# A change to a kernel

A Trainium2 kernel in raw Bass. Each change is traced through the code before it is run; then its result is given, and at the end why.

## The inputs

The reference program's inputs, by name, type and shape:

~~~text
L0_attn_x: float32 [8, 512, 256]
L0_attn_qw: float32 [256, 256]
L0_attn_qb: float32 [256]
L0_attn_kw: float32 [256, 256]
L0_attn_vw: float32 [256, 256]
L0_attn_vb: float32 [256]
L0_attn_ow: float32 [256, 256]
L0_attn_ob: float32 [256]
L0_attn_lna_w: float32 [256]
L0_attn_lnb_w: float32 [256]
L0_attn_lnc_w: float32 [16]
L0_attn_lnd_w: float32 [16]
L0_attn_lqw: float32 [16, 16]
L0_attn_lqb: float32 [16]
L0_attn_lkw: float32 [16, 16]
L0_attn_lkb: float32 [16]
L0_attn_lvw: float32 [16, 16]
L0_attn_lvb: float32 [16]
L0_ffn_router_weight: float32 [32, 256]
L0_ffn_router_bias: float32 [32]
L0_ffn_gate_w: float32 [32, 128, 256]
L0_ffn_up_w: float32 [32, 128, 256]
L0_ffn_down_w: float32 [32, 256, 128]
L0_ffn_shared_gate_w: float32 [256, 256]
L0_ffn_shared_up_w: float32 [256, 256]
L0_ffn_shared_down_w: float32 [256, 256]
~~~

## The kernel

This version passes the check below. Parts that the changes do not touch are left out, as marked.

~~~python
import itertools
from contextlib import ExitStack
import numpy as np
import concourse.bass as bass
from concourse import mybir
F32 = mybir.dt.float32
BF16 = mybir.dt.bfloat16
I32 = mybir.dt.int32
U16 = mybir.dt.uint16
U32 = mybir.dt.uint32
ALU = mybir.AluOpType
ACT = mybir.ActivationFunctionType
AX = mybir.AxisListType
P = 128
BATCH, CTX, D = 8, 512, 256
HEADS, HD = 16, 16
ROWS = 16
TOKENS = BATCH * CTX
TT = TOKENS // P
REST = (CTX - ROWS) // ROWS
E, I, TOPK = 32, 128, 4
GROUPS, GSIZE, TOPG = 4, 8, 2
PAIRS = TOKENS * TOPK
KC = D // P
EPS = 1e-5
MASKED = -1e30
ITERATIONS = 3
DIFF_LIMIT, DIFF_FACTOR = 0.01, 0.1
ROUTE_SCALE = 2.5
CAP = TOKENS + P
SPARE = E * CAP
CAP_TILES = CAP // P
USED_MOST = (PAIRS + E * (P - 1)) // P
GROUPS_OF_TILES = [(1, 5), (5, 9), (9, 17), (17, 25), (25, 32)]
PARTS = [(1, 9), (9, 17), (17, 32)]
HALVES = [(0, 16), (16, 32)]
OUT_GROUPS = [(0, 1), (1, 9), (9, 17), (17, 25), (25, 28), (28, 30), (30, 32)]
LOADS = 8
N_CONSTS = 31
MAGIC = float(0x5f3759df)
HUGE = 3e38
FIXED = 137
PART = 11
LATER = [(a, a + PART) for a in range(FIXED, USED_MOST, PART)]
assert LATER[-1][1] == USED_MOST
MOVES = 4
RING = MOVES * TOPK
NARROW = 26
def move_of(n):
    return n % MOVES if n < NARROW else MOVES // 2 + (n + 1) % (MOVES // 2)
MOVED = [[n for n in range(TT - 1) if move_of(n) == m] for m in range(MOVES)]
ROW = D + 1
EARLY = 32
assert EARLY <= (PARTS[1][1] - 1) * TOPK - E * (P - 1) // P
OUTS = 8
EIDS = 4
TABLE = 160
FIRST_LOADS = 4
SOON = 6
RANK_STEP = 2
STAGE_IN_LOOP = {0: 29, 2: 30, 3: 31}
ADD_IN_LOOP = {3: 13, 6: 14, 7: 15}
ATT_STEPS = 4 + 6 * ITERATIONS - 1 + 2
LOGIT_STEPS = [4 + 6 * it + 2 for it in range(ITERATIONS)]
ROOTS = [1, GROUPS_OF_TILES[0], 1, *GROUPS_OF_TILES[1:4]]
SHARED = TT // 2
FILL_PE = [
    "T0 T1 L0 T2 T3 L1 T4 L2 T5 T6 L3 L4 L5 T7 T8 L6 L7 T9 L8 T10 T11 L9 G0 U0 X0 L10 T12 T13 G1 L11 "
    "T14 T15 L12 U1 L13",
    "G2 T16 D0 T17 L14 L15 T18 U2 T19",
    "T20 L16 D1 T21 G3 U3",
    "L17 L18 T22 D2 T23 G4 L19 X1 L20",
    "L21 D3 L22 L23 U4 G5 T24",
    "T25 U5 L24 T26 G6 T27",
    "D4",
    "T28 U6 D5",
    "L25 L26",
    "T29 G7 L27 T30",
    "U7",
# ... lines 80 to 93 left out
FILL_ACT = [
# ... lines 95 to 122 left out
FILL_DVE = [
# ... lines 124 to 148 left out
assert len(FILL_PE) == len(FILL_ACT) == len(FILL_DVE) == ATT_STEPS + 1
def fill(table, step):
    return [(item[0], int(item[1:])) for item in table[step].split()]
LATE_TURNS = 16
LATE_LOGITS = D // E
TABLE_STEP = 13
KEPT_IN_XNT = 12
ROW_PARTS = [("ob", D), ("bias", E), ("lna", D), ("lnb", D), ("lqb", HD), ("lkb", HD), ("lvb", HD), ("lnc", HD),
             ("lnd", HD)]
FIRST_ROWS = D + E
ROW_AT = {}
for _name, _n in ROW_PARTS:
    ROW_AT[_name] = (sum(n for _, n in ROW_PARTS[:len(ROW_AT)]), _n)
ROW_LEN = sum(n for _, n in ROW_PARTS)
def wait_if(eng, sem, count):
    if count > 0:
        eng.wait_ge(sem, count)
def used_parts(eng, slots, part):
    for a, b in LATER:
        with eng.If(slots > a):
            part(a, b)
def build_program(nc, x, qkvo, gate_up, down, sh_gate_up, sh_down, router, rows, cols, local, out,
                  tokens_dram, pairs_dram):
    ctx = ExitStack()
    with ctx:
        def sb(name, shape, dt=F32):
            return ctx.enter_context(nc.sbuf_tensor(name, shape, dt))
        def sem(name):
            return ctx.enter_context(nc.semaphore(name))
        two_banks = [ctx.enter_context(nc.psum_tensor(f"two_banks{i}", [P, 2, 512], F32)) for i in range(4)]
# ... lines 179 to 184 left out
        slots_dram = nc.dram_tensor("slots_dram", (SPARE + P, ROW), F32).ap()
# ... lines 186 to 191 left out
        def by_expert(first, k):
            at = first + sum(spans[:k])
            return routed[:, at:at + spans[k]].rearrange("p (e t) -> p e t", e=E)
# ... lines 195 to 213 left out
        used = sb("used", [1, 4], I32)
        tables = sb("tables", [1, 2, TABLE], I32)
        chunk = sb("chunk", [P, 3, E + 1])
        blank_at = sb("blank_at", [1, E], I32)
        first_slot = sb("first_slot", [P, E])
        next_slot = sb("next_slot", [P, E])
        def row(name):
            a, n = ROW_AT[name]
            return row_sb[:, a:a + n]
# ... lines 223 to 225 left out
        def piece(k, n=1):
            return scratch[:, k * TT * E:(k + n) * TT * E]
# ... lines 228 to 231 left out
        def att(k, n=1):
            return scratch[:, 2 * TT * E + TT * E // 2 + k * D:2 * TT * E + TT * E // 2 + (k + n) * D]
        work_flat = work[:, :, :].rearrange("p m n -> p (m n)")
        def att_w(k, n=1):
            return work_flat[:, k * D:(k + n) * D]
        load4 = gu_w[:, 0:2 * LOADS].rearrange("p (s e) c i -> p s (e c i)", s=LOADS
                                               ).rearrange("p s (k d) -> p s k d", k=TOPK)
        small = sb("small", [P, 7, TT * GROUPS // 2])
        e_row = sb("e_row", [P, 9, E])
# ... lines 241 to 244 left out
        iota_u = sb("iota_u", [P, 2])
        ecol = sb("ecol", [P, 8])
        loopb = sb("loopb", [P, 26 * D])
        def lb(k, n=1):
            return loopb[:, k * D:(k + n) * D]
# ... lines 250 to 324 left out
        tables_ready = sem("tables_ready")
# ... lines 326 to 365 left out
        def y_ps(u):
            return bank[6 + u % 2][:, 0:D]
# ... lines 368 to 373 left out
        def _(sp):
            sp.dma_start(x_sb[:, 0, :], x[:, 0:ROWS, :]).then_inc(att_x_in, 16)
            sp.dma_start(row_sb[:, 0:FIRST_ROWS], rows[:, 0:FIRST_ROWS].to_broadcast([P, FIRST_ROWS])).then_inc(ob_in, 16)
            for g, (a, b) in enumerate(GROUPS_OF_TILES):
                sp.dma_start(x_sb[:, a:b, :].rearrange("p j d -> p (j d)"),
# ... lines 379 to 390 left out
            sp.dma_start(slots_dram[SPARE:SPARE + P, :], blank[:, :]).then_inc(spare_made, 16)
            sp.wait_ge(slots_ready, len(PARTS))
            for m in range(2):
                e = slice(8 * m, 8 * m + 8)
# ... lines 395 to 397 left out
            sp.dma_start(gu_w[:, 16:26], gate_up[:, 16:26]).then_inc(gu_in[1], 16)
            sp.wait_ge(norm_ready, len(GROUPS_OF_TILES) + 1)
            sp.dma_start(dn_w[:, 0:18], down[:, 0:18]).then_inc(dn_in[0], 16)
            sp.wait_ge(up_done, SHARED - 2)
# ... lines 402 to 404 left out
            blanks_at = {}
            def make_blank(e):
                if e == 0:
                    sp.wait_ge(blanks_known, 1)
                first = e // EIDS * EIDS
                if first not in blanks_at:
                    _, blanks_at[first] = nc.values_load_multi_w_load_instructions(
                        blank_at[0:1, first:first + EIDS], engines=(mybir.EngineType.SP,), min_val=0, max_val=SPARE - P,
                        skip_runtime_bounds_check_because="a slot of an expert that is followed by P or more rows of its own")
                sp.dma_start(slots_dram[bass.ds(blanks_at[first][e % EIDS], P), :], blank[:, :]).then_inc(blanked, 16)
            rows_at = {}
            def load_row(u):
                first = u // EIDS * EIDS
                if first not in rows_at:
                    _, rows_at[first] = nc.values_load_multi_w_load_instructions(
                        tables[0:1, 1, first:first + EIDS], engines=(mybir.EngineType.SP,), min_val=0,
                        max_val=SPARE, skip_runtime_bounds_check_because="clamped to the spare rows where the table is made")
                return rows_at[first][u % EIDS]
            def load_tile(u):
                if u < RING:
                    sp.wait_ge(moved[u], 16 * len(MOVED[u // TOPK]))
                else:
                    sp.wait_ge(x_turned, u - RING + 1)
                    sp.wait_ge(scattered[(u - RING) % OUTS], 16 * ((u - RING) // OUTS + 1))
                sp.dma_start(xg[:, u % RING, 0:ROW], slots_dram[bass.ds(load_row(u), P), :]).then_inc(xg_in[u % RING], 16)
            sp.wait_ge(tables_ready, 1)
            last = PARTS[1][1] - 2
            for n in range(last - MOVES + 1, last + 1):
                for k in range(TOPK):
                    sp.wait_ge(moved[move_of(n) * TOPK + k], 16 * (MOVED[move_of(n)].index(n) + 1))
            for u in range(FIXED):
                if u == FIRST_LOADS:
                    sp.wait_ge(up_done, SHARED)
                    sp.dma_start(gu_w[:, E - 2:], gate_up[:, E - 2:]).then_inc(gu_in[1], 16)
                if u == EARLY:
                    sp.wait_ge(moved_last, 16 * TOPK)
                    sp.wait_ge(blanked, 16 * E)
                    sp.wait_ge(tables_ready, 2)
                load_tile(u)
                if EARLY // 2 <= u < EARLY:
                    for e in range(2 * u - EARLY, 2 * u - EARLY + 2):
                        make_blank(e)
            for k in range(OUTS):
                sp.wait_ge(scattered[k], 16 * len(range(k, FIXED, OUTS)))
            def part(a, b):
                rows_at.clear()
                for u in range(a, b):
                    load_tile(u)
            slots = sp.value_load(used[0:1, 0:1], min_val=0, max_val=USED_MOST)
            used_parts(sp, slots, part)
            sp.wait_ge(parts_scattered, 1)
            def store(a, b):
                if a == 0:
                    sp.dma_start(out[:, 0:ROWS, :], x_sb[:, 0, :]).then_inc(stored, 16)
                else:
                    sp.dma_start(out_rest[:, :, (a - 1) * D:(b - 1) * D],
                                 x_sb[:, a:b, :].rearrange("p j d -> p (j d)")).then_inc(stored, 16)
            for n in range(TT):
                if n >= LOADS:
                    sp.wait_ge(tile_summed, n - LOADS + 1)
                sp.dma_start(load4[:, n % LOADS].rearrange("p k d -> p (k d)"), pair_tiles[:, n, :]
                             ).then_inc(pairs_in[n % LOADS], 16)
                for a, b in OUT_GROUPS:
                    if b == n - LOADS + 1:
                        store(a, b)
            for a, b in OUT_GROUPS:
                if b > TT - LOADS:
                    sp.wait_ge(tile_summed, b)
                    store(a, b)
            sp.wait_ge(stored, 16 * len(OUT_GROUPS))
        @block.gpsimd
        def _(pool):
            made = [0]
            def const(ins):
                made[0] += 1
                ins.then_inc(consts_made, 1)
                pool.wait_ge(consts_made, made[0])
# ... lines 482 to 486 left out
            def inverse_root(what):
                rstds[0] += 1
                pool.wait_ge(var_ready, rstds[0])
                a, b = (0, 1) if what == 1 else what
                pool.tensor_tensor(rstd[:, a:b], var_e[:, a:b], half[:, a:b], ALU.pow).then_inc(rstd_ready, 1)
# ... lines 492 to 499 left out
            pool.memset(blank[:, 0:D], 0.0).then_inc(blank_made, 1)
            pool.iota(blank[:, D:ROW].bitcast(I32), [[0, 1]], base=PAIRS, channel_multiplier=0).then_inc(blank_made, 1)
            inverse_root(ROOTS[0])
            const(pool.memset(batch_mask[:, :, :], 0.0))
# ... lines 504 to 528 left out
            def move(n):
                t = (n + 1) % TT
                if t == 0:
                    pool.wait_ge(slots_ready, len(PARTS) + 1)
                else:
                    pool.wait_ge(slots_ready, 1 + [a <= t < b for a, b in PARTS].index(True))
# ... lines 535 to 538 left out
                for k in range(TOPK):
                    r = move_of(n) * TOPK + k
                    at = t * TOPK + k
                    pool.indirect_dma_start(out=slots_dram,
                                            out_offset=bass.IndirectOffsetOnAxis(ap=slot_i[:, at:at + 1], axis=0),
                                            in_=xg[:, r, 0:ROW] if n < TT - 1 else xg_last[:, k, 0:ROW], in_offset=None
                                            ).then_inc(moved[r] if n < TT - 1 else moved_last, 16)
                    pool.memset(pause[:, n * TOPK + k:n * TOPK + k + 1], 0.0)
            def scatter(u):
                pool.wait_ge(y_ready, u + 1)
                pool.indirect_dma_start(out=pairs_dram,
                                        out_offset=bass.IndirectOffsetOnAxis(
                                            ap=xg[:, u % RING, D:ROW].bitcast(I32), axis=0),
                                        in_=yb[u % OUTS], in_offset=None, bounds_check=PAIRS - 1,
                                        oob_is_err=False).then_inc(scattered[u % OUTS], 16)
# ... lines 554 to 558 left out
            for u in range(SOON, FIXED):
                scatter(u)
            pool.wait_ge(tables_ready, 2)
            slots = pool.value_load(used[0:1, 0:1], min_val=0, max_val=USED_MOST)
            def part(a, b):
                for u in range(a, b):
                    scatter(u)
                for k in range(OUTS):
                    pool.wait_ge(scattered[k], 16 * len(range(k, b, OUTS)))
            used_parts(pool, slots, part)
            pool.sem_inc(parts_scattered, 1)
        @block.scalar
        def _(act):
# ... lines 572 to 586 left out
            def keep_turned(n):
                act.wait_ge(xn_turned, n + 1)
                act.activation(xnT[:, n], early_turn_ps[n], ACT.Copy).then_inc(xnT_ready, 1)
            def scores(a, b, ps):
                act.activation(sc3[:, a:b, :], ps.rearrange("p (t e) -> p t e", e=E), ACT.Sigmoid
                               ).then_inc(scores_done, 1)
            table_loads = [0]
            def load_table(function):
                at = table_loads[0]
                act.activation(table_out[:, at:at + 1], half[:, 0:1], function)
                table_loads[0] += 1
            def stage(n):
# ... lines 599 to 610 left out
                act.activation(rows_of[:, :, D:ROW].rearrange("p r a -> p (r a)").bitcast(I32),
                               pair_ids[:, t * TOPK:(t + 1) * TOPK], ACT.Copy).then_inc(staged, 1)
            def work(step):
                for kind, j in fill(FILL_ACT, step):
                    if kind == "T":
# ... lines 616 to 625 left out
                    elif kind == "C":
# ... lines 627 to 630 left out
                        else:
                            act.wait_ge(logits_done, b - 1 if j < len(PARTS) else TT)
                            scores(a, b, logit_0_ps if a == 0 else logit_ps[j][:, 0:(b - a) * E])
                    elif kind == "Z":
# ... lines 635 to 645 left out
                    elif kind == "E":
                        load_table(ACT.Exp)
                        act.wait_ge(att_exp, 2 * j + 1)
                        act.activation(prob, prob, ACT.Exp, scale=float(HD) ** -0.5).then_inc(att_exp, 1)
                        load_table(ACT.Silu)
            act.wait_ge(consts_made, 1)
            for step in range(ATT_STEPS):
                work(step)
                if step + 1 in LOGIT_STEPS:
                    act.wait_ge(att_pe, step + 1)
                    act.activation(at_T[:, :, :].rearrange("p c t -> p (c t)"), att_ps[1][:, 0:D], ACT.Copy
                                   ).then_inc(att_ready, 1)
                if step - 1 in LOGIT_STEPS:
                    act.wait_ge(att_pe, step + 1)
                    act.activation(probT[:, :, :].rearrange("p j t -> p (j t)"), att_ps[3][:, :], ACT.Copy
                                   ).then_inc(att_ready, 1)
            work(ATT_STEPS)
            def keep_x(u):
                act.wait_ge(x_turned, u + 1)
                if u >= 2:
                    act.wait_ge(gu_done, u - 1)
                act.activation(xT[:, u % 2], turn_ps[u % 2], ACT.Copy).then_inc(xT_ready, 1)
            def gate(u):
                act.wait_ge(gu_done, u + 1)
                wait_if(act, hid_ready, u - 1)
                act.activation(silu[:, u % 2, 0:I], bank[2 + u % 2][:, 0:I], ACT.Silu).then_inc(silu_done, 1)
            def keep_y(u):
                act.wait_ge(y_done, u + 1)
                wait_if(act, scattered[u % OUTS], 16 * (u // OUTS))
                act.activation(yb[u % OUTS], y_ps(u), ACT.Copy).then_inc(y_ready, 1)
            def part(a, b):
                keep_x(a)
                keep_x(a + 1)
                for u in range(a, b):
                    if u in STAGE_IN_LOOP:
                        stage(STAGE_IN_LOOP[u])
                    gate(u)
                    if u + 2 < b:
                        keep_x(u + 2)
                    if u > a + 1:
                        keep_y(u - 2)
                for u in range(b - 2, b):
                    keep_y(u)
            part(0, FIXED)
            act.wait_ge(tables_ready, 2)
            slots = act.value_load(used[0:1, 0:1], min_val=0, max_val=USED_MOST)
            used_parts(act, slots, part)
        @block.tensor
        def _(pe):
            pe.wait_ge(consts_made, 3)
            turned = [0]
            def turn(n):
                turned[0] = n + 1
                pe.wait_ge(xn_ready, n + 1)
                if n >= LATE_TURNS:
                    pe.wait_ge(xnT_ready, n)
                    wait_if(pe, logits_kept, (n - LATE_TURNS) // LATE_LOGITS)
                elif n >= 2:
                    pe.wait_ge(xnT_ready, n - 1)
                src = xn[:, n % 4, :] if n < TT - 1 else at_d
                for c in range(KC):
                    ins = pe.transpose(early_turn_ps[n][:, c, :], src[:, c * P:(c + 1) * P], ident[:, :])
                ins.then_inc(xn_turned, 1)
            def logits(n, o):
                pe.wait_ge(xnT_ready, n + 1)
                for c in range(KC):
                    ins = pe.matmul(o, xnT[:, n, c, :], rt_w[:, c, :], start=(c == 0), stop=(c == KC - 1),
                                    skip_group_check=True)
                ins.then_inc(logits_done, 1)
            def logits_of_tile(n):
                if n >= LATE_TURNS:
                    pe.wait_ge(xnT_ready, turned[0])
                if n == TT - 1:
                    logits(n, logit_0_ps)
                    return
                if n >= LATE_TURNS:
                    at = (n - LATE_TURNS) % LATE_LOGITS
                    logits(n, late_logit_ps[:, at * E:(at + 1) * E])
                    return
                part, at = [(k, n + 1 - a) for k, (a, b) in enumerate(PARTS) if a <= n + 1 < b][0]
                logits(n, logit_ps[part][:, at * E:(at + 1) * E])
# ... lines 727 to 741 left out
            def gate_or_up(i, weights, o):
                q, m = divmod(i, 2)
                for c in range(KC):
                    ins = pe.matmul(o, weights[:, m, c, :], xnT[:, 4 * q:4 * q + 4, c, :], start=(c == 0), stop=(c == KC - 1))
                return ins
            def work(step):
                for kind, j in fill(FILL_PE, step):
                    if kind == "T":
# ... lines 750 to 780 left out
            def turn_table(nth):
                pe.wait_ge(ecol_ready, nth)
                for c in range(2 * nth):
                    ins = pe.matmul(table_ps[:, c, :], ecol[:, c:c + 1], ident[:, :], start=True, stop=True)
                ins.then_inc(table_turned, 1)
            step = [0]
            def after_dve():
                work(step[0])
                step[0] += 1
                pe.wait_ge(att_ready, step[0])
            after_dve()
            pe.wait_ge(scores_done, 1)
# ... lines 793 to 867 left out
            work(ATT_STEPS)
            pe.wait_ge(tables_ready, 1)
            def turn_x(u):
                pe.wait_ge(xg_in[u % RING], 16 * (u // RING + 1))
                wait_if(pe, xT_ready, u - 1)
                for c in range(KC):
                    ins = pe.transpose(turn_ps[u % 2][:, c, :], xg[:, u % RING, c * P:(c + 1) * P], ident[:, :])
                ins.then_inc(x_turned, 1)
# ... lines 876 to 888 left out
            def turn_hid(u):
                pe.wait_ge(hid_ready, u + 1)
                wait_if(pe, hidT_ready, u - 1)
                pe.transpose(bank[4 + u % 2][:, 0:P], hid[:, u % 2, 0:I], ident[:, :]).then_inc(hid_turned, 1)
            def down_of(u, eid):
                pe.wait_ge(hidT_ready, u + 1)
                if u == 0:
                    pe.wait_ge(dn_in[0], 16)
                    pe.wait_ge(dn_in[1], 16)
                    pe.wait_ge(pair_kept, SHARED)
                elif u >= 2:
                    pe.wait_ge(y_ready, u - 1)
                w = dn_w[:, bass.ds(eid, 1), :].rearrange("p a d -> p (a d)")
                ins = pe.matmul(y_ps(u), hidT[:, u % 2, 0:P], w, start=True, stop=True)
                ins.then_inc(y_done, 1)
            def part(a, end):
                ids = {}
                def load_ids(u):
                    first = u // EIDS * EIDS
                    if first not in ids:
                        _, ids[first] = nc.values_load_multi_w_load_instructions(
                            tables[0:1, 0, first:first + EIDS], engines=(mybir.EngineType.PE,), min_val=0, max_val=E - 1,
                            skip_runtime_bounds_check_because="clamped to E - 1 where the table is made")
                def eid(u):
                    return ids[u // EIDS * EIDS][u % EIDS]
                load_ids(a)
                turn_x(a)
                load_ids(a + 1)
                turn_x(a + 1)
                for u in range(a, end):
                    gate_up_of(u, eid(u))
                    if u == TABLE_STEP:
                        turn_table(2)
                    if u == RANK_STEP + 1:
                        pe.wait_ge(blanks_known, 1)
                    if u > a:
                        turn_hid(u - 1)
                    if u > a + 1:
                        down_of(u - 2, eid(u - 2))
                    if u == RANK_STEP:
                        rank(len(PARTS))
                    elif u == TABLE_STEP:
                        pe.wait_ge(tables_ready, 2)
                    if u + 2 < end:
                        load_ids(u + 2)
                        turn_x(u + 2)
                turn_hid(end - 1)
                down_of(end - 2, eid(end - 2))
                down_of(end - 1, eid(end - 1))
# ... lines 938 to 941 left out
        def _(dve):
            done = [0]
            def seq(ins):
                done[0] += 1
                ins.then_inc(dve_seq, 1)
                dve.wait_ge(dve_seq, done[0])
            roots = [0]
            def root():
                roots[0] += 1
                dve.wait_ge(rstd_ready, roots[0])
            def ask_root(a, b):
                dve.tensor_scalar(var_e[:, a:b], mv[:, a:b, 1:2].rearrange("p t a -> p (t a)"), EPS, None, ALU.add
                                  ).then_inc(var_ready, 1)
            def shifts(a, b):
                root()
                dve.scalar_tensor_tensor(shift[:, a:b], mv[:, a:b, 0:1].rearrange("p t a -> p (t a)"), -1.0,
                                         rstd[:, a:b], ALU.mult, ALU.mult).then_inc(norm_ready, 1)
            def add_bias(g):
                a, b = GROUPS_OF_TILES[g]
                dve.wait_ge(x_in[g], 16)
                seq(dve.tensor_tensor(x_sb[:, a:b, :], x_sb[:, a:b, :],
                                      row("ob").unsqueeze(1).to_broadcast([P, b - a, D]), ALU.add))
            def moments(g):
                a, b = GROUPS_OF_TILES[g]
                for t in range(a, b):
                    ins = dve.bn_stats(stats[:, t, :], x_sb[:, t, :])
                seq(ins)
                for t in range(a, b):
                    ins = dve.bn_aggr(mv[:, t, :], stats[:, t, :])
                seq(ins)
            def statistics(g):
                add_bias(g)
                if g:
                    shifts(*GROUPS_OF_TILES[g - 1])
                moments(g)
                ask_root(*GROUPS_OF_TILES[g])
            def newton(dst, what, tmp):
                seq(dve.tensor_scalar(dst.bitcast(I32), what.bitcast(I32), 1, None, ALU.logical_shift_right))
                seq(dve.tensor_scalar(dst.bitcast(I32), dst.bitcast(I32), -1.0, MAGIC, ALU.mult, ALU.add))
                for _ in range(3):
                    seq(dve.scalar_tensor_tensor(tmp, dst, -0.5, dst, ALU.mult, ALU.mult))
                    seq(dve.tensor_tensor(tmp, tmp, what, ALU.mult))
                    ins = seq(dve.scalar_tensor_tensor(dst, tmp, 1.5, dst, ALU.add, ALU.mult))
            def chosen(a, b, nth, work):
                n = b - a
                TG = n * GROUPS
# ... lines 988 to 1007 left out
                def groups(k):
                    return small[:, k, 0:TG].rearrange("p (t g) -> p t g", g=GROUPS)
# ... lines 1010 to 1035 left out
                if a == 0:
                    dve.tensor_scalar(hot_0[:, :], masked[:, 0, :], -HUGE, None, ALU.is_equal).then_inc(hot_ready, 1)
                else:
                    k = nth - 1
                    if k:
                        dve.tensor_copy(hot[k][:, :, 0], prefix[k - 1][:, :, spans[k - 1] // E - 1])
                    seq(dve.tensor_scalar(hot[k][:, :, 1:], masked.rearrange("p t e -> p e t"), -HUGE, None, ALU.is_equal))
                    dve.tensor_tensor_scan(prefix[k].rearrange("p e t -> p (e t)"), resets[k].rearrange("p e t -> p (e t)"),
                                           hot[k].rearrange("p e t -> p (e t)"), 0.0, ALU.mult, ALU.add
                                           ).then_inc(hot_ready, 1)
                yield
            def slots_of(a, b, nth, counts, start, chosen_of):
                n = b - a
                placed_ab = placed3[:, a:b]
                dve.wait_ge(rank_done, nth)
                seq(dve.tensor_tensor(placed_ab, counts.rearrange("p (t e) -> p t e", e=E),
                                      start[:, :].unsqueeze(1).to_broadcast([P, n, E]), ALU.add))
                seq(dve.tensor_tensor(placed_ab, chosen_of, placed_ab, ALU.mult))
                yield
                for t in range(a, b):
                    ins = dve.max(top8[:, t, :], placed3[:, t, :])
                seq(ins)
                dve.tensor_scalar(slot_i[:, a * TOPK:b * TOPK].rearrange("p (t k) -> p t k", k=TOPK), top8[:, a:b, 0:TOPK],
                                  -1.0, None, ALU.add).then_inc(slots_ready, 1)
                yield
            passed2 = e_row[:, 5:9, :].rearrange("p k e -> p (k e)")
            placed = sel
            placed3 = placed.rearrange("p (t e) -> p t e", e=E)
            pieces = [itertools.chain(chosen(*PARTS[k], k + 1, early_work), slots_of(*PARTS[k], k + 1, rank_ps[k], first_slot,
                                                                                   hot[k][:, :, 1:].rearrange("p e t -> p t e")))
                      for k in range(len(PARTS))]
            pieces.append(itertools.chain(chosen(0, 1, len(PARTS) + 1, late_work),
                                          slots_of(0, 1, len(PARTS) + 1, rank_ps[-1], next_slot,
                                                   hot_0[:, :].unsqueeze(1))))
            def next_of(part):
                next(pieces[part])
            def know_next():
                seq(dve.tensor_tensor(next_slot[:, :], total_ps, first_slot[:, :], ALU.add))
            total, number, counts, ends, step = (e_row[:, k, :] for k in range(5))
            number = number.bitcast(I32)
            before, taken = chunk[:, 0, :], chunk[:, 1, :]
            def passed_by(columns):
                n = len(columns)
                passed, steps = (e_row[:, 5, :], e_row[:, 6, :]) if n == 1 else (passed2[:, 0:E * n], passed2[:, E * n:2 * E * n])
                passed = passed.rearrange("p (c e) -> p c e", e=E)
                steps = steps.rearrange("p (c e) -> p c e", e=E)
                for c in columns:
                    ins = dve.tensor_tensor(passed[:, c, :], ends, iota_u[:, c:c + 1].to_broadcast([P, E]), ALU.is_le)
                seq(ins)
                seq(dve.tensor_tensor(steps, passed, step.unsqueeze(1).to_broadcast([P, n, E]), ALU.mult))
                dve.tensor_reduce(ecol[:, 4:4 + n], passed, AX.X, ALU.add)
                seq(dve.tensor_reduce(ecol[:, 6:6 + n], steps, AX.X, ALU.add))
                seq(dve.tensor_scalar(ecol[:, 0:n], ecol[:, 4:4 + n], float(E - 1), None, ALU.min))
            def early_counts():
                seq(dve.tensor_copy(number, early_total_ps))
                seq(dve.tensor_scalar(number, number, 7, None, ALU.logical_shift_right))
                seq(dve.tensor_copy(counts, number))
            def early_table():
                seq(dve.tensor_tensor_scan(ends, chunk[:, 2, 0:E], counts, 0.0, ALU.add, ALU.add))
                seq(dve.tensor_scalar(step, counts, -1.0, float(CAP_TILES), ALU.mult, ALU.add))
                seq(dve.tensor_scalar(before[:, 1:], ends, float(EARLY), None, ALU.min))
                seq(dve.tensor_tensor(taken[:, 0:E], before[:, 1:], before[:, 0:E], ALU.subtract))
                passed_by([0])
                seq(dve.tensor_tensor(ecol[:, 1:2], ecol[:, 6:7], iota_u[:, 0:1], ALU.add))
                dve.tensor_scalar(ecol[:, 1:2], ecol[:, 1:2], float(SPARE // P), None, ALU.min).then_inc(ecol_ready, 1)
            def keep_early_table():
                dve.wait_ge(table_turned, 1)
                dve.tensor_copy(tables[0:1, 0, 0:EARLY], table_ps[:, 0, 0:EARLY])
                dve.tensor_scalar(tables[0:1, 1, 0:EARLY], table_ps[:, 1, 0:EARLY], float(P), None, ALU.mult
                                  ).then_inc(tables_ready, 1)
            def late_table():
                seq(dve.tensor_tensor(total, last_total_ps, next_slot[:, :], ALU.add))
                dve.tensor_scalar(blank_at[0:1, :], total[0:1, :], -1.0, None, ALU.add).then_inc(blanks_known, 1)
                yield
                seq(dve.scalar_tensor_tensor(number, total, float(P - 1), first_slot[:, :], ALU.add, ALU.subtract))
                seq(dve.tensor_scalar(number, number, 7, None, ALU.logical_shift_right))
                seq(dve.tensor_copy(counts, number))
                seq(dve.tensor_tensor_scan(ends, chunk[:, 2, 0:E], counts, 0.0, ALU.add, ALU.add))
                yield
                seq(dve.tensor_copy(used[0:1, 0:1], ends[0:1, E - 1:E]))
                seq(dve.scalar_tensor_tensor(step, counts, -1.0, taken[:, 1:], ALU.mult, ALU.add))
                seq(dve.tensor_scalar(step, step, float(CAP_TILES), None, ALU.add))
                seq(dve.scalar_tensor_tensor(ends, ends, float(EARLY), before[:, 1:], ALU.add, ALU.subtract))
                yield
                passed_by([0, 1])
                yield
                seq(dve.scalar_tensor_tensor(ecol[:, 2:4], ecol[:, 6:8], taken[:, 0:1], iota_u[:, :], ALU.add, ALU.add))
                dve.tensor_scalar(ecol[:, 2:4], ecol[:, 2:4], -float(EARLY), float(SPARE // P), ALU.add, ALU.min
                                  ).then_inc(ecol_ready, 1)
            def keep_late_table():
                dve.wait_ge(table_turned, 2)
                late = TABLE - P
                dve.tensor_copy(tables[0:1, 0, EARLY:P], table_ps[:, 0, EARLY:])
                dve.tensor_copy(tables[0:1, 0, P:], table_ps[:, 1, 0:late])
                dve.tensor_scalar(tables[0:1, 1, EARLY:P], table_ps[:, 2, EARLY:], float(P), None, ALU.mult)
                dve.tensor_scalar(tables[0:1, 1, P:], table_ps[:, 3, 0:late], float(P), None, ALU.mult
                                  ).then_inc(tables_ready, 1)
            pes, exps, ahead = [0], [0], [0]
            def to_pe(ins):
                ins.then_inc(att_ready, 1)
            taken_of = [0] * len(pieces)
            def statistic(k):
                a, b = GROUPS_OF_TILES[3 + k // 3]
                if k in (0, 3):
                    add_bias(3 + k // 3)
                elif k in (1, 4):
# ... lines 1142 to 1144 left out
                elif k == 2:
                    shifts(a, b)
                else:
                    seq(dve.tensor_scalar(var_e[:, a:b], mv[:, a:b, 1:2].rearrange("p t a -> p (t a)"), EPS, None, ALU.add))
                    newton(rstd[:, a:b], var_e[:, a:b], half_root[:, 0:b - a])
                    dve.scalar_tensor_tensor(shift[:, a:b], mv[:, a:b, 0:1].rearrange("p t a -> p (t a)"), -1.0,
                                             rstd[:, a:b], ALU.mult, ALU.mult).then_inc(norm_ready, 1)
            def prepare(k):
                if k == 0:
                    centre = hst[:, 5, 0:4]
                    biases = row_sb[:, ROW_AT["lqb"][0]:ROW_AT["lqb"][0] + 2 * HD].rearrange("p (m d) -> p m d", m=2)
                    for i, what in enumerate((local_sb[:, 0:2, :], biases)):
                        mean = centre[:, 2 * i:2 * i + 2]
                        seq(dve.tensor_reduce(mean, what, AX.X, ALU.add))
                        seq(dve.tensor_scalar(mean, mean, 1.0 / HD, None, ALU.mult))
                        seq(dve.tensor_tensor(what, what, mean.unsqueeze(2).to_broadcast([P, 2, HD]), ALU.subtract))
                elif k == 1:
                    for m in range(3):
# ... lines 1163 to 1167 left out
            def add_pair(j):
                dve.wait_ge(pair_kept, j + 1)
                dve.wait_ge(staged, 2 * (2 * j + 2))
                if j < SHARED - 1:
                    x_of = x_sb[:, 2 * j + 1:2 * j + 3, :].rearrange("p t d -> p (t d)")
                    dve.tensor_tensor(x_of, x_of, pair_kept_in[j], ALU.add).then_inc(pair_added, 1)
                else:
                    dve.tensor_tensor(x_sb[:, TT - 1, :], x_sb[:, TT - 1, :], pair_kept_in[j][:, 0:D], ALU.add)
                    seq(dve.tensor_tensor(x_sb[:, 0, :], x_sb[:, 0, :], pair_kept_in[j][:, D:], ALU.add))
                    dve.sem_inc(pair_added, 1)
            def work(step):
                for kind, j in fill(FILL_DVE, step):
                    if kind == "N":
# ... lines 1181 to 1202 left out
            def from_pe():
                pes[0] += 1
                for step in range(ahead[0], pes[0]):
                    work(step)
                ahead[0] = pes[0]
                dve.wait_ge(att_pe, pes[0])
            def while_exp():
                work(pes[0])
                ahead[0] = pes[0] + 1
            def by_scalar():
                pes[0] += 1
            dve.wait_ge(att_x_in, 16)
            x0 = x_sb[:, 0, :]
            def ask_centre(src):
                seq(dve.bn_stats(stats[:, 0, :], src))
                seq(dve.bn_aggr(mv[:, 0, :], stats[:, 0, :]))
                ask_root(0, 1)
            def centre_row(dst, src):
                root()
                seq(dve.tensor_scalar(dst, src, mv[:, 0, 0:1], rstd[:, 0:1], ALU.subtract, ALU.mult))
# ... lines 1223 to 1248 left out
            def heads(ap):
                return ap.rearrange("p (h d) -> p h d", d=HD)
            def per_head(ap):
                return ap.unsqueeze(2).to_broadcast([P, HEADS, HD])
            def per_dim(ap):
                return ap.unsqueeze(1).to_broadcast([P, HEADS, HD])
            def head_roots():
                seq(dve.tensor_tensor(at_d, at_c, at_c, ALU.mult))
                seq(dve.tensor_reduce(hst[:, 0, :], heads(at_d), AX.X, ALU.add))
                seq(dve.tensor_scalar(hst[:, 2, :], hst[:, 0, :], 1.0 / HD, EPS, ALU.mult, ALU.add))
                newton(hst[:, 3, :], hst[:, 2, :], hst[:, 6, :])
            def head_norm(dst, ps, bias, weight):
                seq(dve.tensor_tensor(heads(at_c), heads(ps), per_dim(row(bias)), ALU.add))
                head_roots()
                seq(dve.tensor_tensor(heads(at_c), heads(at_c), per_head(hst[:, 3, :]), ALU.mult))
                return dve.tensor_tensor(heads(dst), heads(at_c), per_dim(row(weight)), ALU.mult)
# ... lines 1265 to 1277 left out
            def per_row(ap):
                return ap.unsqueeze(2).to_broadcast([P, HEADS, 32])
            def difference():
                seq(dve.tensor_tensor(at_b, att_out[:, 1, :], att_out[:, 0, :], ALU.subtract))
                dve.tensor_reduce(dsum[:, 0:1], at_b, AX.X, ALU.add, apply_absolute_value=True
                                  ).then_inc(diff_ready, 1)
            def decide():
                dve.wait_ge(diff_summed, 1)
                seq(dve.tensor_scalar(dsum[:, 1:2], diff_ps, 1.0 / (TOKENS * D), None, ALU.mult))
                seq(dve.tensor_scalar(dsum[:, 2:3], dsum[:, 1:2], DIFF_FACTOR, DIFF_LIMIT, ALU.mult, ALU.add))
                seq(dve.tensor_tensor(dsum[:, 3:4], dsum[:, 1:2], dsum[:, 2:3], ALU.is_lt))
                seq(dve.tensor_copy(stop_i[:, :], dsum[:, 3:4]))
            for it in range(ITERATIONS):
# ... lines 1291 to 1304 left out
                exps[0] += 2
                dve.tensor_tensor(prob3, prob3, per_row(hst[:, 0, :]), ALU.subtract).then_inc(att_exp, 1)
                while_exp()
                dve.wait_ge(att_exp, exps[0])
# ... lines 1309 to 1335 left out
            work(ATT_STEPS)
            sum4 = small[:, 6, 0:TT]
            def weights(part):
                h, part = divmod(part, 3 * TOPK + 2)
                a, b = HALVES[h]
                k, op = divmod(part, 3)
                if k < TOPK and op == 0:
                    seq(dve.tensor_tensor(tmp3[:, a:b], placed3[:, a:b], top8[:, a:b, k:k + 1].to_broadcast([P, b - a, E]),
                                          ALU.is_equal))
                elif k < TOPK and op == 1:
                    seq(dve.tensor_tensor(tmp3[:, a:b], tmp3[:, a:b], sc3[:, a:b], ALU.mult))
                elif k < TOPK:
                    seq(dve.tensor_reduce(wts[:, a:b, k:k + 1], tmp3[:, a:b], AX.X, ALU.add))
                elif op == 0:
                    seq(dve.tensor_reduce(sum4[:, a:b], wts[:, a:b, :], AX.X, ALU.add))
                    seq(dve.tensor_scalar(sum4[:, a:b], sum4[:, a:b], 1e-20, None, ALU.add))
                else:
                    seq(dve.reciprocal(sum4[:, a:b], sum4[:, a:b]))
                    seq(dve.tensor_scalar(sum4[:, a:b], sum4[:, a:b], ROUTE_SCALE, None, ALU.mult))
                    seq(dve.tensor_tensor(wts[:, a:b, :], wts[:, a:b, :],
                                          sum4[:, a:b].unsqueeze(2).to_broadcast([P, b - a, TOPK]), ALU.mult))
            def hidden(u):
                dve.wait_ge(silu_done, u + 1)
                wait_if(dve, hid_turned, u - 1)
                dve.tensor_tensor(hid[:, u % 2, 0:I], silu[:, u % 2, 0:I], bank[2 + u % 2][:, I:2 * I], ALU.mult
                                  ).then_inc(hid_ready, 1)
            def keep_hid(u):
                dve.wait_ge(hid_turned, u + 1)
                wait_if(dve, y_done, u - 1)
                dve.tensor_copy(hidT[:, u % 2, 0:P], bank[4 + u % 2][:, 0:P]).then_inc(hidT_ready, 1)
            def part(a, end):
                late = late_table()
                for u in range(a, end):
                    if u == RANK_STEP + 1:
                        next_of(3)
                        next_of(3)
                    if RANK_STEP + 1 <= u <= RANK_STEP + 5:
                        next(late, None)
                    if u == TABLE_STEP:
                        keep_late_table()
                    if u in ADD_IN_LOOP:
                        add_pair(ADD_IN_LOOP[u])
                    hidden(u)
                    if u > a:
                        keep_hid(u - 1)
                    if 14 <= u < 14 + 2 * (3 * TOPK + 2):
                        weights(u - 14)
                keep_hid(end - 1)
            part(0, FIXED)
            slots = dve.value_load(used[0:1, 0:1], min_val=0, max_val=USED_MOST)
            used_parts(dve, slots, part)
            for n in range(0, TT, 2):
                for k in range(TOPK):
                    for i, m in enumerate((n, n + 1)):
                        if k == 0:
                            dve.wait_ge(pairs_in[m % LOADS], 16 * (m // LOADS + 1))
                        else:
                            dve.wait_ge(added, n * (TOPK - 1) + 2 * (k - 1) + i + 1)
                        ins = dve.scalar_tensor_tensor(x_sb[:, m, :], load4[:, m % LOADS, k, :],
                                                       wts[:, m, k:k + 1], x_sb[:, m, :], ALU.mult, ALU.add)
                        if k < TOPK - 1:
                            ins.then_inc(added, 1)
                        else:
                            ins.then_inc(tile_summed, 1)
def kernel(**inputs):
# ... lines 1401 to 1403 left out
    def chunked(w):
        w = w.reshape(*w.shape[:-2], -1, P, w.shape[-1])
        return np.ascontiguousarray(np.moveaxis(w, -2, 0))
# ... lines 1407 to 1410 left out
    arrays = {
# ... lines 1412 to 1420 left out
        "in_local": np.ascontiguousarray(
            np.stack([np.tile(a[n].T, (P // HD, 1)) for n in ("lqw", "lkw", "lvw")], axis=1)),
    }
    nc = bacc.Bacc("TRN2", target_bir_lowering=False, num_devices=1)
    args = [nc.dram_tensor(n, v.shape, mybir.dt.from_np(v.dtype), kind="ExternalInput").ap()
            for n, v in arrays.items()]
    out = nc.dram_tensor("out", (BATCH, CTX, D), F32, kind="ExternalOutput").ap()
    tokens_dram = nc.dram_tensor("tokens_dram", (TOKENS, D), F32).ap()
    pairs_dram = nc.dram_tensor("pairs_dram", (PAIRS, D), F32).ap()
# ... lines 1430 to 1433 left out
~~~

## The check

Each version is built for the chip and then run in the instruction-level simulator with its race detector on. The run must end, and the outputs must be finite and agree with the reference within bounds. A version can fail by a data race, a semaphore race, a deadlock, NaN or inf, wrong values, a read of memory that it has not written, or a refusal by the build. The simulator fills memory that was never written with NaN and refuses most reads of bytes that still belong to an earlier tile. The race detector takes semaphore waits and drains, with what follows from them, as order. Queue order serves between TensorE's matmuls and transposes, except in the row-tile case below; on another engine it does not order a compute instruction's write after an earlier compute instruction's read, whatever the distance. It also counts as data races, when nothing orders them, two engines on one PSUM bank and 32-partition quadrant, reads included; two matmuls from different row tiles of one tiling mode into one bank and quadrant; and two Pool instructions in which different Q7 cores both read or both write the same 16 partitions, the cores being counted from each operand's start partition. A wait on an engine's compute instruction covers its earlier compute instructions. Most reads of SBUF or PSUM bytes last written under another tensor's name are refused, padding included.

## Change 1, to the kernel above

~~~diff
--- before.py
+++ after.py
@@ -55,6 +55,9 @@
 OUTS = 8
 EIDS = 4
 TABLE = 160
+FULL_LEAST = -(-(PAIRS - E * (P - 1)) // P)
+BLANK_FROM, BLANK_EVERY = 34, 2
+assert EARLY < BLANK_FROM and BLANK_FROM + BLANK_EVERY * (E - 1) < FULL_LEAST
 FIRST_LOADS = 4
 SOON = 6
 RANK_STEP = 2
@@ -438,12 +441,13 @@
                     sp.dma_start(gu_w[:, E - 2:], gate_up[:, E - 2:]).then_inc(gu_in[1], 16)
                 if u == EARLY:
                     sp.wait_ge(moved_last, 16 * TOPK)
+                    sp.wait_ge(tables_ready, 2)
+                if u == FULL_LEAST:
                     sp.wait_ge(blanked, 16 * E)
-                    sp.wait_ge(tables_ready, 2)
                 load_tile(u)
-                if EARLY // 2 <= u < EARLY:
-                    for e in range(2 * u - EARLY, 2 * u - EARLY + 2):
-                        make_blank(e)
+                e, rest = divmod(u - BLANK_FROM, BLANK_EVERY)
+                if 0 <= e < E and rest == 0:
+                    make_blank(e)
             for k in range(OUTS):
                 sp.wait_ge(scattered[k], 16 * len(range(k, FIXED, OUTS)))
             def part(a, b):
@@ -1074,18 +1078,13 @@
             total, number, counts, ends, step = (e_row[:, k, :] for k in range(5))
             number = number.bitcast(I32)
             before, taken = chunk[:, 0, :], chunk[:, 1, :]
-            def passed_by(columns):
-                n = len(columns)
-                passed, steps = (e_row[:, 5, :], e_row[:, 6, :]) if n == 1 else (passed2[:, 0:E * n], passed2[:, E * n:2 * E * n])
-                passed = passed.rearrange("p (c e) -> p c e", e=E)
-                steps = steps.rearrange("p (c e) -> p c e", e=E)
-                for c in columns:
-                    ins = dve.tensor_tensor(passed[:, c, :], ends, iota_u[:, c:c + 1].to_broadcast([P, E]), ALU.is_le)
-                seq(ins)
-                seq(dve.tensor_tensor(steps, passed, step.unsqueeze(1).to_broadcast([P, n, E]), ALU.mult))
-                dve.tensor_reduce(ecol[:, 4:4 + n], passed, AX.X, ALU.add)
-                seq(dve.tensor_reduce(ecol[:, 6:6 + n], steps, AX.X, ALU.add))
-                seq(dve.tensor_scalar(ecol[:, 0:n], ecol[:, 4:4 + n], float(E - 1), None, ALU.min))
+            def passed_by_early():
+                passed, steps = e_row[:, 5, :], e_row[:, 6, :]
+                seq(dve.tensor_tensor(passed, ends, iota_u[:, 0:1].to_broadcast([P, E]), ALU.is_le))
+                seq(dve.tensor_tensor(steps, passed, step, ALU.mult))
+                dve.tensor_reduce(ecol[:, 4:5], passed, AX.X, ALU.add)
+                seq(dve.tensor_reduce(ecol[:, 6:7], steps, AX.X, ALU.add))
+                seq(dve.tensor_scalar(ecol[:, 0:1], ecol[:, 4:5], float(E - 1), None, ALU.min))
             def early_counts():
                 seq(dve.tensor_copy(number, early_total_ps))
                 seq(dve.tensor_scalar(number, number, 7, None, ALU.logical_shift_right))
@@ -1095,7 +1094,7 @@
                 seq(dve.tensor_scalar(step, counts, -1.0, float(CAP_TILES), ALU.mult, ALU.add))
                 seq(dve.tensor_scalar(before[:, 1:], ends, float(EARLY), None, ALU.min))
                 seq(dve.tensor_tensor(taken[:, 0:E], before[:, 1:], before[:, 0:E], ALU.subtract))
-                passed_by([0])
+                passed_by_early()
                 seq(dve.tensor_tensor(ecol[:, 1:2], ecol[:, 6:7], iota_u[:, 0:1], ALU.add))
                 dve.tensor_scalar(ecol[:, 1:2], ecol[:, 1:2], float(SPARE // P), None, ALU.min).then_inc(ecol_ready, 1)
             def keep_early_table():
@@ -1103,21 +1102,45 @@
                 dve.tensor_copy(tables[0:1, 0, 0:EARLY], table_ps[:, 0, 0:EARLY])
                 dve.tensor_scalar(tables[0:1, 1, 0:EARLY], table_ps[:, 1, 0:EARLY], float(P), None, ALU.mult
                                   ).then_inc(tables_ready, 1)
+            late_ends, late_step = small[:, 4, :], small[:, 5, :]
+            late_n, late_from = passed2[:, 0:2 * E], passed2[:, 2 * E:4 * E]
+            late_passed = small[:, 0:2, :]
+            late_steps = small[:, 2:4, :]
             def late_table():
                 seq(dve.tensor_tensor(total, last_total_ps, next_slot[:, :], ALU.add))
                 dve.tensor_scalar(blank_at[0:1, :], total[0:1, :], -1.0, None, ALU.add).then_inc(blanks_known, 1)
                 yield
-                seq(dve.scalar_tensor_tensor(number, total, float(P - 1), first_slot[:, :], ALU.add, ALU.subtract))
-                seq(dve.tensor_scalar(number, number, 7, None, ALU.logical_shift_right))
-                seq(dve.tensor_copy(counts, number))
-                seq(dve.tensor_tensor_scan(ends, chunk[:, 2, 0:E], counts, 0.0, ALU.add, ALU.add))
+                whole, all_of = late_n[:, 0:E], late_n[:, E:]
+                for over, dst in ((0, whole), (P - 1, all_of)):
+                    seq(dve.scalar_tensor_tensor(number, total, float(over), first_slot[:, :], ALU.add, ALU.subtract))
+                    seq(dve.tensor_scalar(number, number, 7, None, ALU.logical_shift_right))
+                    seq(dve.tensor_copy(dst, number))
                 yield
-                seq(dve.tensor_copy(used[0:1, 0:1], ends[0:1, E - 1:E]))
-                seq(dve.scalar_tensor_tensor(step, counts, -1.0, taken[:, 1:], ALU.mult, ALU.add))
-                seq(dve.tensor_scalar(step, step, float(CAP_TILES), None, ALU.add))
-                seq(dve.scalar_tensor_tensor(ends, ends, float(EARLY), before[:, 1:], ALU.add, ALU.subtract))
+                dve.tensor_copy(late_from[:, 0:E - 1], taken[:, 1:E])
+                dve.tensor_scalar(late_from[:, E - 1:E], whole[:, 0:1], -float(E * CAP_TILES), None, ALU.add)
+                dve.tensor_copy(late_from[:, E:2 * E - 1], whole[:, 1:])
+                dve.memset(late_from[:, 2 * E - 1:], 0.0)
+                dve.tensor_tensor(late_step[:, 0:E], whole, taken[:, 0:E], ALU.subtract)
+                seq(dve.tensor_tensor(late_step[:, E:], all_of, whole, ALU.subtract))
+                for h in range(2):
+                    ins = dve.tensor_tensor_scan(late_ends[:, h * E:(h + 1) * E], chunk[:, 2, 0:E],
+                                                 late_step[:, h * E:(h + 1) * E], 0.0, ALU.add, ALU.add)
+                seq(ins)
+                seq(dve.tensor_scalar(late_ends[:, E:], late_ends[:, E:], late_ends[:, E - 1:E], None, ALU.add))
                 yield
-                passed_by([0, 1])
+                seq(dve.tensor_scalar(used[0:1, 0:1], late_ends[0:1, 2 * E - 1:], float(EARLY), None, ALU.add))
+                seq(dve.scalar_tensor_tensor(late_step, late_from, float(CAP_TILES), late_n, ALU.add, ALU.subtract))
+                for c in range(2):
+                    ins = dve.tensor_scalar(late_passed[:, c, :], late_ends, iota_u[:, c:c + 1], -float(EARLY),
+                                            ALU.subtract, ALU.is_le)
+                seq(ins)
+                yield
+                seq(dve.tensor_tensor(late_steps, late_passed, late_step.unsqueeze(1).to_broadcast([P, 2, 2 * E]), ALU.mult))
+                dve.tensor_reduce(ecol[:, 4:6], late_passed, AX.X, ALU.add)
+                seq(dve.tensor_reduce(ecol[:, 6:8], late_steps, AX.X, ALU.add))
+                seq(dve.tensor_scalar(ecol[:, 0:2], ecol[:, 4:6], float(E), -float(E), ALU.is_ge, ALU.mult))
+                seq(dve.tensor_tensor(ecol[:, 4:6], ecol[:, 4:6], ecol[:, 0:2], ALU.add))
+                seq(dve.tensor_scalar(ecol[:, 0:2], ecol[:, 4:6], float(E - 1), None, ALU.min))
                 yield
                 seq(dve.scalar_tensor_tensor(ecol[:, 2:4], ecol[:, 6:8], taken[:, 0:1], iota_u[:, :], ALU.add, ALU.add))
                 dve.tensor_scalar(ecol[:, 2:4], ecol[:, 2:4], -float(EARLY), float(SPARE // P), ALU.add, ALU.min
@@ -1369,7 +1392,7 @@
                     if u == RANK_STEP + 1:
                         next_of(3)
                         next_of(3)
-                    if RANK_STEP + 1 <= u <= RANK_STEP + 5:
+                    if RANK_STEP + 1 <= u <= RANK_STEP + 6:
                         next(late, None)
                     if u == TABLE_STEP:
                         keep_late_table()
~~~

### Trace

1. Hunks in order.
   - Constants: `FULL_LEAST`, `BLANK_FROM, BLANK_EVERY = 34, 2` and an assert.
   - SP loop: the `blanked` wait moves from u = 32 to `FULL_LEAST`, and `make_blank` moves from u = 16..31 to u = 34, 36, and so on. `slots_dram`, `blank_at` and SP registers are touched.
   - `passed_by(columns)` becomes `passed_by_early()` on `e_row` rows 5 and 6 and on `ecol`; its call changes.
   - `late_table` is rewritten with views of `small` rows 0 to 5 and `e_row` rows 5 to 8. `ecol`, `used` and `chunk` are also touched.
   - The DVE loop calls `next(late, None)` for one more u.

2. Constants. PAIRS = 16384 and E*(P-1) = 4064. `FULL_LEAST` = ceil(12320/128) = ceil(96.25) = 97. The last blank is at 34 + 2*31 = 96, so the assert holds: 32 < 34 and 96 < 97. For u = 34, divmod(0, 2) gives e = 0; u = 35 has rest 1; u = 96 gives e = 31; u = 98 gives e = 32, rejected by `0 <= e < E`. For u < 34, e is negative. Exactly 32 blanks are issued, so `blanked` reaches 512 and `sp.wait_ge(blanked, 16 * E)` at u = 97 can be met.

3. Can a tile with u < 97 now need blank rows? Each expert has at most 127 pairs outside whole tiles, so the whole tiles number at least 12320/128, that is 97. If the new table lists the 32 early tiles, then all other whole tiles, then partial ones, tiles 0..96 are whole. That order is tested in step 6. The wait stands before `load_tile(97)`, so partial tiles follow the blanks.

4. Do the blanks overlap loads in flight? A blank covers P rows from `blank_at[e]` = total - 1, and `slot_i` is `top8` - 1, so this is the first row after the expert's last. A whole tile ends at or before that row. CAP = 4096 + 128 leaves room before the next expert. With run-time addresses, a load at u = 34..96 and a blank name different rows. The scattered pairs are rows below the blank too. All moves are waited for by u = 32: `moved[u]` for u < 16 and `moved_last` at EARLY stay.
   The wait list of the moved block is complete: `tables_ready` 2 stays at u = 32, before the row registers for 32..35 are loaded. `make_blank(0)` keeps `blanks_known`. Registers live at once are one group of four rows and one group of four blanks, interleaved over more tiles than before but no more at a time.

5. Generator count. The new `late_table` has five yields, hence six segments. The loop calls at u = 3..8, six calls; the last ends the generator and returns the default None. `ecol_ready` 2 is raised at u = 8, and PE asks in `turn_table(2)` at u = 13. DVE reaches u = 8 needing only hidden values of tiles up to 8, which the first loads feed. `keep_late_table` at u = 13 waits on `table_turned` 2, which PE issues after `gate_up_of(13)`. No wait circle is created. SP's u = 32 needs `tables_ready` 2, which depends on tiles around 13, already loaded.

6. Table arithmetic. Segments 0..31 run from `taken[e]` to `whole[e]`; segments 32..63 run from `whole[e]` to `all_of[e]`. With v = u - 32, the row tile is base + from + v minus the previous end. Passing segment s must add:
   - s < 31: 33 + taken[s+1] - whole[s]. The code has `late_from[s]` = taken[s+1], plus CAP_TILES, minus `late_n[s]` = whole[s]. Equal.
   - s = 31: -31*33 + whole[0] - whole[31]. The code has whole[0] - 32*33 + 33 - whole[31]. Equal.
   - s = 32 + e: 33 + whole[e+1] - all_of[e]. `late_from[:, E:2 * E - 1]` copies `whole[:, 1:]` and `late_n` has `all_of`. Equal.
   - s = 63: from 0. The sum then gives 32*33 + v - total, at least 1056 = `SPARE // P`, and the min clamps it to the spare rows.
   The start is taken[0] + iota - 32, as the last segment computes. Example: if taken[0] = 3 and whole[0] = 3, end 0 is 0; at v = 0 segment 0 is passed and the tile is 33 + taken[1], the right one.

7. Comparison and expert id. (late_ends - iota) <= -32 means late_ends <= u - 32. `iota_u` has to be the tile number, with 128 added in column 1, since the old line compared ends + EARLY - before with it and `keep_late_table` reads column 1 as tile P onward. Passed counts 0..31 stay, 32..63 get -32 from `is_ge` times -32, and 64 becomes 32, clamped to 31. `used` = last end + 32, the total of tiles; its maximum is 159. Does whole - taken go negative? The early counts use the floor by shift 7 of a subset of the rows, so taken <= whole.

8. Counts. total - `first_slot` is the pair count. `over` 0 then shift 7 gives the floor; `over` 127 gives the ceiling. `number` is reused in the second trip only after the `seq` on the copy that read it. Integers stay far below 2^24.

9. Hazards in segment 3. Writes go to `late_from` 0..30, 31, 32..62 and 63, so all 64 columns are written before use. `late_step` 0..31 and 32..63 are written, the last under `seq`, and that wait covers the earlier DVE instructions. The scans write separate halves, closed by `seq`. The in-place add reads pointer column 31, outside columns 32..63. In segment 4 `late_step` is rewritten after the scans' reads were waited for. The Trainium skill warns that a pointer scalar just written on DVE is read stale without a wait; `late_ends[:, E - 1:E]` has one, and `taken[:, 0:1]` is old.

10. Is `small` free? Its rows are TT*GROUPS//2 = 64 wide, exactly 2E. Rows 0..5 are used here; `sum4` is row 6 and begins at u = 14 or later. The groups in `chosen` are the printed other users, on DVE. `next_of(3)` twice at u = 3 runs only `slots_of`, which names no `small`. Parts of `chosen` are left out, so every reader cannot be listed, but it runs before and DVE's `seq` waits on `blank_at`'s predecessor and later cover its reads.
   `e_row` rows 5..8: `passed_by_early` used 5 and 6 under `seq`; rows 7 and 8 are freshly written.

11. `ecol` columns 0 and 1 are rewritten at u = 7. PE read them in the first `turn_table`, and `keep_early_table` waits `table_turned` 1 on DVE before the loop's table work. Columns 4..7 are DVE's own, under `seq`; the first reduce is covered by the `seq` on the second.

12. Legality. `late_passed` and `late_steps` are [P, 2, 64]; the reduces give [P, 2]; `late_step.unsqueeze(1)` broadcasts to [P, 2, 64]. All operands start at partition 0 in SBUF, so no quadrant mismatch. `tensor_scalar` takes one pointer and one fp32 immediate. `used` as int32 output of an fp32 add matches other uses. No buffer is added.

13. PE's expert order: early tiles ascending, then whole tiles, then partial ones restarting at expert 0. Ids are run-time registers within 0..31. `gate_up_of` is left out; the restart at tile 32 already existed, since late tiles began again at low experts, so printed lines give no fixed order. Pair results are scattered by id, so order does not change values; blank ids equal PAIRS and exceed the bound.

14. Weighing. No certain fault was found. The riskiest access is the loads of tiles 32..96 beside the blank stores, closed by `whole` being a floor, the bound of 97 and the wait before tile 97. Next is the reuse of `small`, partly unseen. The forecast is a pass.

Verdict before the run: it passes the check (chance of passing: 88 in 100).

### Result

The version passed the check. It also gave the right result on a Trainium2 chip.

## Why change 1 passed

A near version deadlocked:

~~~text
DeadlockException: Deadlock detected!
simulate(): machine quiescent with 25 timeline(s) still parked — deadlock:
  The program has branches, so an instruction said to be still to come may never run.
  Core 0: PE is stuck at I-6205 (Matmult, kernel.py:788): ecol_ready (Sem157) is 1 and must be >= 2. Everything found on this core that adds to it has run; DVE I-11961 (TensorScalarPtr, kernel.py:1099) is the last in program order.
  Core 0: DVE is stuck at I-12221 (TensorCopy, kernel.py:1151): table_turned (Sem158) is 1 and must be >= 2. PE I-6208 (Matmult, kernel.py:788) 
~~~

From that version to this one:

~~~diff
--- before.py
+++ after.py
@@ -1393,5 +1393,5 @@
                         next_of(3)
                         next_of(3)
-                    if RANK_STEP + 1 <= u <= RANK_STEP + 5:
+                    if RANK_STEP + 1 <= u <= RANK_STEP + 6:
                         next(late, None)
                     if u == TABLE_STEP:
~~~

The schedule of the rewritten generator was the easiest thing to break. The new `late_table` has five `yield`s, so six segments, and its sixth holds the second `then_inc(ecol_ready, 1)`. `if RANK_STEP + 1 <= u <= RANK_STEP + 6:` with `RANK_STEP = 2` resumes it at u = 3 to 8, six times.

The near version kept `+ 5`: five resumptions, u = 3 to 7, so the sixth segment was never emitted. Its message fits. PE is stuck in a matmul with `ecol_ready` at 1, needing 2, everything found that adds to it having run; that is `pe.wait_ge(ecol_ready, nth)` in `turn_table(2)`. DVE is stuck in a TensorCopy with `table_turned` at 1, needing 2: `keep_late_table`. The rule comes from the code: Python emits a segment only when `next` reaches it. The `None` in `next(late, None)` hides a spare call, and a missing call raises nothing because no line checks that the generator has ended. The old generator had five segments, so `+ 5` was right there.

The delayed blanks hold by arithmetic: at least 97 whole tiles precede partial ones, the last blank follows the load of tile 96, and `sp.wait_ge(blanked, 16 * E)` precedes tile 97. No shown run tests removing that wait.

The trace in hindsight. The forecast was right. Step 5 decided the place the near version tests: five yields, six segments, calls at u = 3 to 8. Step 5 is false in "needing only hidden values of tiles up to 8": `next` precedes `hidden(u)`, so at u = 8 only `hidden` through 7 has been issued, and `add_pair` at u = 3, 6, 7 also waits on `pair_kept` and `staged`, `slots_of` on `rank_done`. The conclusion survives.

Steps 3, 4 and 6 recount correctly (97, 96, 33, 1056), but step 4's first free row depends on left-out `rank` and `first_slot` setup. Step 10 rests on left-out parts of `chosen`, and step 13 leaves `gate_up_of` open; the pass settles these for the check.

To carry over. When a change adds a `yield` to a generator driven by a fixed range of `next(..., None)` calls, count segments against calls and find which segment holds the semaphore increment another engine waits for.
